# A change to a kernel

A Trainium2 kernel in raw Bass. Each change is traced through the code before it is run; then its result is given, and at the end why.

## The inputs

From the reference program:

~~~python
kernel_name = 'mk_adaln_attn_ffn_d1_seqx_r8_f5a783'
~~~

The reference program's inputs, by name, type and shape:

~~~text
x: float32 [32, 32, 512]
itok_Bx16_0_63: int32 [32, 16]
itok_B_207_1644: int32 [32]
itok_B_14_62: int32 [32]
L0_cond_Wq: float32 [4096, 512]
L0_cond_Wk: float32 [1024, 512]
L0_cond_Wv: float32 [1024, 512]
L0_cond_Wo: float32 [512, 4096]
L0_cond_q_norm_w: float32 [128]
L0_cond_k_norm_w: float32 [128]
L0_cond_k_cache: float32 [64, 32, 8, 128]
L0_cond_v_cache: float32 [64, 32, 8, 128]
L0_attn_Lambda_ri: float32 [64, 2]
L0_attn_p_ri: float32 [64, 2]
L0_attn_q_ri: float32 [64, 2]
L0_attn_Vc_ri: float32 [64, 64, 2]
L0_attn_Ct_ri: float32 [1, 64, 2]
L0_attn_Bp: float32 [64, 1]
L0_attn_D: float32 [1]
L0_attn_log_step: float32 [1]
L0_cond2_W: float32 [512, 512]
L0_cond2_b: float32 [512]
L0_cond2_lora_A: float32 [64, 512, 16]
L0_cond2_lora_B: float32 [64, 512, 16]
L0_ffn_W: float32 [512, 512]
L0_ffn_b: float32 [512]
L0_ffn_Wq: float32 [256, 512]
L0_ffn_Wk: float32 [256, 512]
L0_ffn_A: float32 [8, 16, 512]
L0_ffn_Bm: float32 [8, 512, 16]
~~~

## The kernel

This version passes the check below. Parts that the changes do not touch are left out, as marked.

~~~python
from contextlib import ExitStack
import numpy as np
import concourse.bass as bass
from concourse import mybir
F32 = mybir.dt.float32
F32R = mybir.dt.float32r
I32 = mybir.dt.int32
ALU = mybir.AluOpType
ACT = mybir.ActivationFunctionType
AX = mybir.AxisListType
ds = bass.ds
P = 128
BATCH, SEQ, HID = 32, 32, 512
D, HQ, HK = 128, 32, 8
PAGES, PSIZE, NPP = 64, 32, 16
LC = NPP * PSIZE
LK = LC + SEQ
PRING = 4
HALVES = 2
HB = BATCH // HALVES
HT = HB * SEQ
TILES = HT // P
KC = HID // P
GU = 4
UNITS = HK // GU
NS = GU - 1
NSB = UNITS * NS
SLOTS = 4
NSTATE = 64
RANK, NLORA = 16, 64
EXPERTS, DK = 8, 32
GRP = P // RANK
NGRP = HB // GRP
BLOCKS = 24
PROJ = 12 * TILES
KU = 2 * TILES
NQK = 10 * TILES
LAG = 6
STEPS = HB * HK
QUADS = STEPS // GU
BIG = 2.0 ** 100
MAGIC = 12582912.0
TWO_PI = 2.0 * np.pi
# ... lines 44 to 46 left out
PI_LO = 3.14159250
EPS = 1e-6
POOL_FIRST = 8
SCALE = 1.0 / float(np.sqrt(D))
LORA_SCALING = 2.0
IN_RANGE = "the block table names pages of the cache"
SPLIT = 9
CONST_PARTS = [("ident", P), ("iota", LC), ("invf", D // 2), ("seqpos", 1), ("lmask", GRP * SEQ),
               ("opr", 4), ("opi", 4), ("omr", 4), ("omi", 4)]
CONST_AT = {}
# ... lines 57 to 60 left out
NCONST = _at
# ... lines 62 to 64 left out
    def put(name, a):
        c[:, CONST_AT[name][0]:CONST_AT[name][1]] = a
# ... lines 67 to 81 left out
def build(nc, xT_d, w_d, amat_d, bmT_d, kpages_d, vpages_d, lA_d, lB_d, rows_d, vcT_d, bp_d, dls_d,
          norm_d, bias_d, table_d, lens_d, lens_td, ids_d, const_d, dft_d, out_d):
    kn_d = nc.dram_tensor("k_new", (BATCH, UNITS, D, GU * SEQ), F32, kind="Internal").ap()
    vn_d = nc.dram_tensor("v_new", (BATCH, GU * SEQ, UNITS * D), F32, kind="Internal").ap()
    kp_t = nc.dram_tensor("conv_kernel", (2 * HID,), F32, kind="Internal")
    kp_d = kp_t.ap()
    with ExitStack() as ctx:
        def sb(name, shape, dt=F32):
            return ctx.enter_context(nc.sbuf_tensor(name, shape, dt))
        def sem(name):
            return ctx.enter_context(nc.semaphore(name))
        PS = ctx.enter_context(nc.psum_tensor("PS", [P, 8 * 512], F32))
        def bank(n):
            return PS[:, 512 * n:512 * (n + 1)]
        KSZ, VSZ = (NPP + 1) * HK * PSIZE, 4 * HK * D + UNITS * D
        KVSZ = 18944
        with nc.sbuf_tensor("qo_parts", [P, HB * HQ * SEQ], F32R) as qo_parts, \
                nc.sbuf_tensor("ring_parts", [P, SLOTS * KC * 512], F32R) as ring_parts, \
                nc.sbuf_tensor("kv_parts", [P, KVSZ], F32R) as kv_parts:
# ... lines 101 to 109 left out
        probT = sb("probT", [P, 2, LC])
        mask = sb("mask", [P, 2, LK])
# ... lines 112 to 130 left out
        def con(name):
            a, b = CONST_AT[name]
            return consts[:, a:b]
        ident = con("ident")
        oT = qo[:, :].rearrange("p (b n t) -> p b n t", b=HB, n=HQ)
        oT_lo = qo_parts[:, :].rearrange("p (b n t) -> p b n t", b=HB, n=HQ)
        def slot_lo(n):
            return ring_parts[:, n * 2048:(n + 1) * 2048].rearrange("p (c n) -> p c n", c=KC)
        def slot(n):
            return ring[:, n * 2048:(n + 1) * 2048].rearrange("p (c n) -> p c n", c=KC)
        def prob(n):
            at = 3 * 2048 + (n - 1) * LK
            return prob0[:, :] if n == 0 else ring[:, at:at + LK]
        prob_new = ring[:, 3 * 2048 + 3 * LK:3 * 2048 + 3 * LK + UNITS * P].rearrange("p (u x) -> p u x", u=UNITS)
        def kbuf(u):
            return kv[:, u * KSZ:(u + 1) * KSZ].rearrange("p (j g t) -> p j g t", g=HK, t=PSIZE)
        def kbuf_lo(u):
            return kv_parts[:, u * KSZ:(u + 1) * KSZ].rearrange("p (j g t) -> p j g t", g=HK, t=PSIZE)
        def vbuf(u):
            at = 2 * KSZ + u * VSZ
            return kv[:, at:at + 4 * HK * D].rearrange("p (c n) -> p c n", c=4)
        def vnew(u):
            at = 2 * KSZ + u * VSZ + 4 * HK * D
            return kv[:, at:at + UNITS * D]
# ... lines 155 to 168 left out
        lA = kv[:, 6144:7168].rearrange("p (b c n) -> p b c n", b=HB, c=KC)
        lB = kv[:, 7168:8192].rearrange("p (g n) -> p g n", g=NGRP)
        amat = kv[:, 8192:8704].rearrange("p (c n) -> p c n", c=KC)
        bmT = kv[:, 8704:9216]
        def part(at, n):
            return qo[:, at:at + n]
        uT = part(0, 2048).rearrange("p (c n) -> p c n", c=KC)
        x1T = part(2048, 2048).rearrange("p (c n) -> p c n", c=KC)
        zT = part(4096, 2048).rearrange("p (c n) -> p c n", c=KC)
        outT = part(6144, 2048).rearrange("p (c n) -> p c n", c=KC)
        z_hi = qo_parts[:, 0:2048].rearrange("p (c n) -> p c n", c=KC)
        z_lo = qo_parts[:, 13312:15360].rearrange("p (c n) -> p c n", c=KC)
        last_hi = kv_parts[:, 0:4096].rearrange("p (b c n) -> p b c n", b=2, c=KC)
        inter = part(8192, 512)
# ... lines 183 to 185 left out
        whT = part(11264, 512)
# ... lines 187 to 189 left out
        def scratch(n):
            free[0] += n
            return kv[:, free[0] - n:free[0]]
# ... lines 193 to 207 left out
        S = scratch(32).rearrange("p (r v c) -> p r v c", r=2, v=4)
# ... lines 209 to 221 left out
        w_in = [sem(f"w_in{n}") for n in range(SLOTS)]
# ... lines 223 to 230 left out
        out_done = sem("out_done")
# ... lines 232 to 245 left out
        w_free = sem("w_free")
# ... lines 247 to 287 left out
        u_ready = sem("u_ready")
        u_act = sem("u_act")
        u_dve = sem("u_dve")
        y_ready = sem("y_ready")
        x1_ready = sem("x1_ready")
        inter_ready = sem("inter_ready")
        interm = sem("interm")
        lora_packed = sem("lora_packed")
        z_ready = sem("z_ready")
        z_read = sem("z_read")
        zhi_ready = sem("zhi_ready")
        zlo_ready = sem("zlo_ready")
        lhi_ready = sem("lhi_ready")
        llo_ready = sem("llo_ready")
# ... lines 302 to 310 left out
        o_ready = sem("o_ready")
        out_ready = sem("out_ready")
# ... lines 313 to 317 left out
        NMISC = 3 + 2 + 4
        @block.sync
        def _(sp):
# ... lines 321 to 323 left out
            def load_w(h, n, i=0):
                if n < 4:
                    sp.wait_ge(w_free, h * (BLOCKS // 2) + n + 1)
                elif n < 16:
                    sp.wait_ge(proj_ready, h * PROJ + i * (4 * TILES) + (n - 3) * TILES)
                else:
                    sp.wait_ge(w_free, h * (BLOCKS // 2) + n - 11)
                if n == 20:
                    sp.wait_ge(kp_out, 16)
                    src = bass.AP(kp_t, 1, [[1, P], [P, KC], [1, HID]])
                    sp.dma_start(slot(n % SLOTS), src).then_inc(w_in[n % SLOTS], 16)
                    return
                m = n if n < 20 else n - 1
                src = w_d[ds(i * SLOTS + m, 1), :, :].rearrange("a p n -> (a p) n")
                sp.dma_start(ring[:, (n % SLOTS) * 2048:(n % SLOTS + 1) * 2048], src)\
                    .then_inc(w_in[n % SLOTS], 16)
            def load_x(h):
                sp.dma_start(xA, xT_d[:, h * HT:(h + 1) * HT].rearrange("(c p) t -> p c t", p=P))\
                    .then_inc(x_in, 16)
# ... lines 343 to 350 left out
            with sp.Fori(0, HALVES) as h:
# ... lines 352 to 369 left out
                    def load_page(j):
                        sp.dma_start(kbuf(par)[:, j, :, :].rearrange("p g t -> p (g t)"),
                                     kpages_d[ds(pages[j], 1), :, :].rearrange("a p n -> (a p) n"))\
                            .then_inc(k_in[par], 16)
# ... lines 374 to 412 left out
                sp.dma_start(amat.rearrange("p c n -> p (c n)"), amat_d).then_inc(last_in, 16)
                sp.dma_start(bmT, bmT_d).then_inc(last_in, 16)
                for b in range(HB):
                    which = sp.value_load(ids[0:1, ds(h * HB + b, 1)], min_val=0, max_val=NLORA - 1)
# ... lines 417 to 423 left out
                    load_w(h, n)
                with sp.If(h < 1):
                    sp.dma_start(table[:, :], table_d[:, HB * NPP:]).then_inc(table_in, 16)
                    load_x(1)
                    for n in range(3):
                        load_w(1, n)
                sp.wait_ge(out_ready, KC * (h + 2))
                sp.dma_start(out_d[:, ds(h * HT, HT)].rearrange("(c p) t -> p c t", p=P), outT)\
                    .then_inc(out_done, 16)
                with sp.If(h < 1):
                    load_w(1, 3)
                sp.wait_ge(out_done, 16 * (h + 1))
                sp.sem_inc(half_free, 1)
            sp.wait_ge(out_done, 16 * HALVES)
        @block.gpsimd
        def _(pool):
            with pool.Fori(0, HALVES) as h:
                def lower(n, c, i=0):
                    pool.wait_ge(bhi_ready, h * PROJ + i * (4 * KC) + n * KC + c + 1)
                    pool.sem_inc(pool_past, 1)
                    nc.gpsimd.tensor_tensor(slot_lo(n % SLOTS)[:, c, :], slot(n % SLOTS)[:, c, :],
                                            block_hi[:, (n % 2) * KC + c, :], ALU.subtract)\
                        .then_inc(blo_ready, 1)
# ... lines 447 to 454 left out
                def v_pages(b, n):
                    _, pages = nc.values_load_multi_w_load_instructions(
                        table[0:1, ds(b * NPP, n)],
                        engines=(mybir.EngineType.Pool,), min_val=0, max_val=PAGES - 1,
                        skip_runtime_bounds_check_because=IN_RANGE)
                    return pages
                def load_v(j, page):
                    pool.dma_start(vbuf(0)[32 * (j % 4):32 * (j % 4) + 32, j // 4, :],
                                   vpages_d[ds(page, 1), :, :].rearrange("a p n -> (a p) n"))\
                        .then_inc(vp_in, 16)
                def scale_probs(b, g, early=False):
                    u, a = g // GU, g % GU
                    pool.wait_ge(rinv_ready, h * STEPS + b * HK + g + 1)
                    if a == 0 and not early:
                        pool.wait_ge(new_turned, h * QUADS + b * UNITS + u - 1)
                    pool.sem_inc(pool_past, 1)
                    main, new = prob(g % PRING)[:, 0:LC], prob(g % PRING)[:, LC:LK]
                    nc.gpsimd.tensor_scalar(prob_new[:, u, a * SEQ:(a + 1) * SEQ], new, rinv[:, g:g + 1], 1.0,
                                            ALU.mult, ALU.mult).then_inc(new_scaled, 1)
                    nc.gpsimd.tensor_scalar(main, main, rinv[:, g:g + 1], 1.0, ALU.mult, ALU.mult)\
                        .then_inc(p_ready, 1)
                def lower_keys(b, par, first, last=False):
                    for g in range(HK):
                        s = h * STEPS + b * HK + g
# ... lines 479 to 504 left out
                for head in range(HQ):
                    n, a = head // 4, head % 4
                    pool.wait_ge(whi_ready, h * HQ + head + 1)
                    pool.sem_inc(pool_past, 1)
                    nc.gpsimd.tensor_tensor(slot_lo(n % SLOTS)[:, a, :], slot(n % SLOTS)[:, a, :],
# ... lines 510 to 513 left out
                for n in range(2 * KC):
                    pool.wait_ge(lhi_ready, h * (2 * KC) + n + 1)
                    pool.sem_inc(pool_past, 1)
                    nc.gpsimd.tensor_tensor(slot_lo(2 + n // KC)[:, n % KC, :], slot(2 + n // KC)[:, n % KC, :],
                                            last_hi[:, n // KC, n % KC, :], ALU.subtract)\
                        .then_inc(llo_ready, 1)
        @block.scalar
        def _(act):
# ... lines 522 to 532 left out
            with act.Fori(0, HALVES) as h:
                def upper(n, c, i=0):
                    if c == 0:
                        act.wait_ge(w_in[n % SLOTS], h * (16 * BLOCKS // SLOTS) + i * 16 + 16 * (n // SLOTS + 1))
                        if n >= 2:
                            act.wait_ge(proj_ready, h * PROJ + i * (4 * TILES) + (n - 1) * TILES)
                    nc.scalar.activation(block_hi[:, (n % 2) * KC + c, :], slot(n % SLOTS)[:, c, :], ACT.Copy)\
                        .then_inc(bhi_ready, 1)
                def store_v(col, m):
# ... lines 542 to 547 left out
                    else:
                        act.wait_ge(vn_out[m % 2], h * (32 * KU) + 64 * (2 * col + m // 2))
                    nc.scalar.activation(stage[:, m % 2, :], bank(m), ACT.Copy).then_inc(v_read, 1)
                    act.wait_ge(v_read, h * (2 * TILES) + col * TILES + m + 1)
                    for n in range(4):
# ... lines 553 to 572 left out
                def root(n, dst, src):
                    act.wait_ge(var_ready, 3 * h + n + 1)
                    nc.scalar.activation(dst, src, ACT.Sqrt).then_inc(root_ready, 1)
# ... lines 576 to 590 left out
                def keep_q(n, i=0):
                    q = n - KU
                    act.wait_ge(turned, h * NQK + i * (4 * TILES) + n + 1)
                    m, blk = q % TILES, q // TILES
                    dst = qo[:, m * 4096:(m + 1) * 4096].rearrange("p (b g x) -> p b g x", b=4, g=HK)
                    dst = dst[:, :, i * 4 + blk, :].rearrange("p b (a t) -> p b a t", a=4)
                    nc.scalar.activation(dst, bank(4 + n % 2).rearrange("p (a b t) -> p b a t", a=4, b=4),
                                         ACT.Copy).then_inc(turn_read, 1)
                act.wait_ge(x_in, 16 * (h + 1))
                for c in range(KC):
                    nc.scalar.activation(x_hi[:, c, :], xA[:, c, :], ACT.Copy).then_inc(xhi_ready, 1)
                    upper(0, c)
                for c in range(KC):
# ... lines 604 to 637 left out
                def upper_q(u, at):
                    nc.scalar.activation(q_hi[:, u, :], qo[:, ds(at, NS * D)], ACT.Copy).then_inc(qhi_ready, 1)
                    nc.scalar.activation(q_now[:, u, :], qo[:, ds(at + NS * D, D)], ACT.Copy).then_inc(q_copied, 1)
                def upper_keys(b, par, g):
                    if g == 0:
                        act.wait_ge(k_in[par], h * (136 * HB) + (b - par) * 136 + 272)
                    e = g // GU * NS + g % GU
                    nc.scalar.activation(k_hi[:, e % 2, :].rearrange("p (j t) -> p j t", t=PSIZE),
                                         kbuf(par)[:, :, g, :], ACT.Copy).then_inc(khi_ready, 1)
                def mask_of(b, par):
                    nc.scalar.activation(rq[:, par, :], rowscale[:, ds(b * HK, HK)], ACT.Copy).then_inc(mask_ready, 1)
                    nc.scalar.activation(mask[:, par, 0:LC], con("iota"), ACT.Relu,
                                         bias=lens_b[:, ds(h * HB + b, 1)]).then_inc(mask_ready, 1)
                def spread_new(b, u):
                    act.wait_ge(new_turned, h * QUADS + b * UNITS + u + 1)
                    if not (isinstance(b, int) and b == 0 and u == 0):
                        act.wait_ge(o_done, h * QUADS + b * UNITS + u)
                    act.sem_inc(act_past, 1)
                    for a in range(GU):
                        rows = slice(a * SEQ, (a + 1) * SEQ)
                        nc.scalar.activation(spread[rows, a * P:(a + 1) * P], PS[rows, 2560:2688], ACT.Copy)\
                            .then_inc(spread_ready, 1)
                def keep_o(b, u):
                    act.wait_ge(o_done, h * QUADS + b * UNITS + u + 1)
                    act.sem_inc(act_past, 1)
                    nc.scalar.activation(qo[:, ds(b * (HQ * SEQ) + u * GU * D, GU * D)], bank(6 + u), ACT.Copy)\
                        .then_inc(ot_read, 1)
                def step(b, par, g, first, last=False):
                    s = h * STEPS + b * HK + g
                    if (g + 2) % GU < NS and not (last and g + 2 >= HK):
# ... lines 668 to 705 left out
                for head in range(HQ):
                    n, a = head // 4, head % 4
                    if a == 0:
                        act.wait_ge(w_in[n % SLOTS], h * 96 + 16 * (4 + n // SLOTS))
                    if head >= 4:
                        act.wait_ge(parts_used, h * HQ + head - 2)
                    nc.scalar.activation(whi[:, a, :], slot(n % SLOTS)[:, a, :], ACT.Copy)\
                        .then_inc(whi_ready, 1)
                    nc.scalar.activation(ohi[:, a, :].rearrange("p (b t) -> p b t", b=HB),
                                         oT[:, :, head, :], ACT.Copy).then_inc(ohi_ready, 1)
                    if head == 10:
                        with act.If(h < 1):
                            act.wait_ge(bvec_ready, 1)
                            for v in range(2):
                                nc.scalar.activation(svec[:, 6 + 2 * v, :], bank(7)[:, v * NSTATE:(v + 1) * NSTATE],
                                                     ACT.Copy).then_inc(bvec_copied, 1)
                for c in (3, 2):
                    act.wait_ge(u_ready, 4 * h + 4)
                    nc.scalar.activation(uT[:, c, :], bank(c), ACT.Copy).then_inc(u_act, 1)
                for b in range(2):
                    act.wait_ge(w_in[2 + b], h * 96 + 96)
                    for c in range(KC):
                        nc.scalar.activation(last_hi[:, b, c, :], slot(2 + b)[:, c, :], ACT.Copy)\
                            .then_inc(lhi_ready, 1)
                for c in range(KC):
                    act.wait_ge(z_ready, 4 * h + c + 1)
                    nc.scalar.activation(zT[:, c, :], bank(1 + c), ACT.Identity, bias=bias[:, c:c + 1])\
                        .then_inc(z_read, 1)
                    act.wait_ge(z_read, 4 * h + c + 1)
                    nc.scalar.activation(z_hi[:, c, :], zT[:, c, :], ACT.Copy).then_inc(zhi_ready, 1)
                for m in range(TILES):
                    act.wait_ge(qk_ready, 4 * h + m + 1)
                    nc.scalar.activation(qf[:, m, :], PS[:, 2560 + (m % 2) * 512:2816 + (m % 2) * 512],
                                         ACT.Copy).then_inc(q_read, 1)
                act.wait_ge(shifted, h + 1)
                nc.scalar.activation(small[:, 2, :], small[:, 1, :], ACT.Exp, scale=1.0 / float(np.sqrt(DK)))\
                    .then_inc(exped, 1)
                act.wait_ge(wht_ready, h + 1)
                nc.scalar.activation(whT, bank(4), ACT.Copy).then_inc(wht_read, 1)
        @block.tensor
        def _(pe):
            def transform():
                pe.wait_ge(roots_ready, 1)
                for c in range(4):
                    for r in range(2):
                        mm = nc.tensor.matmul(PS[0:1, 3584:4096], S[:, r, 0, c:c + 1], dft[:, r, c, :],
                                              start=(c == 0 and r == 0), stop=(c == 3 and r == 1))
                mm.then_inc(kern_ready, 1)
            with pe.Fori(0, HALVES) as h:
                def turn(n, i=0):
                    at = h * NQK + i * (4 * TILES) + n
                    pe.wait_ge(rot_ready, at + 1)
                    if n >= 2:
                        pe.wait_ge(turn_read, at - 1)
                    for a in range(4):
                        mm = nc.tensor.transpose(bank(4 + n % 2)[:, a * P:(a + 1) * P],
                                                 rot[:, n % 8, a * D:(a + 1) * D], ident)
                    mm.then_inc(turned, 1)
                def whole_block(n, i=0, after=None):
# ... lines 765 to 767 left out
                    for m in range(TILES):
# ... lines 769 to 789 left out
                        if after is not None and after + m >= 0:
                            turn(after + m, i)
                pe.wait_ge(out_ready, KC * (h + 1))
                whole_block(0)
                with pe.If(h < 1):
# ... lines 795 to 805 left out
                def scores(b, par, g, first):
# ... lines 807 to 813 left out
                    if a == NS:
# ... lines 815 to 818 left out
                        nc.tensor.matmul(PS[:, at + mid:at + LK], q_now[:, u, :], raw[:, SPLIT:NPP + 1, g, :],
                                         start=True, stop=True).then_inc(s_ready, 1)
                        return
                    if a == 0:
# ... lines 823 to 837 left out
                    nc.tensor.matmul(PS[:, at + mid:at + LK], q_lo[:, u, q], hi[:, mid:LK],
                                     start=False, stop=True).then_inc(s_ready, 1)
                def turn_probs(b, g, first):
                    s = h * STEPS + b * HK + g
                    pe.wait_ge(p_ready, s + 1)
                    if not (first and g < 1):
                        pe.wait_ge(pt_main, s)
                    for c in range(4):
                        mm = nc.tensor.transpose(PS[:, 2048 + c * P:2048 + (c + 1) * P],
                                                 prob(g % PRING)[:, c * P:(c + 1) * P], ident)
                        if c == 0 and g == HK - 3:
                            mm.then_inc(k_free, 1)
                    mm.then_inc(pt_ready, 1)
                def turn_new(b, u, first):
                    pe.wait_ge(new_scaled, h * STEPS + b * HK + (u + 1) * GU)
                    if not (first and u == 0):
                        pe.wait_ge(spread_ready, GU * (h * QUADS + b * UNITS + u))
                    nc.tensor.transpose(PS[:, 2560:2688], prob_new[:, u, :], ident).then_inc(new_turned, 1)
                def values(b, par, g, first):
                    s = h * STEPS + b * HK + g
# ... lines 858 to 874 left out
                def values_new(b, par, u, first):
                    if first and u == 0:
                        pe.wait_ge(spread_clear, h + 1)
                    pe.wait_ge(spread_ready, GU * (h * QUADS + b * UNITS + u + 1))
                    nc.tensor.matmul(bank(6 + u), vnew(par)[:, u * D:(u + 1) * D], spread, start=False, stop=True)\
                        .then_inc(o_done, 1)
# ... lines 881 to 907 left out
                pe.wait_ge(ot_read, QUADS * (h + 1))
                for head in range(HQ):
                    n, a = head // 4, head % 4
                    w, o = slot_lo(n % SLOTS)[:, a, :], oT_lo[:, :, head, :]
                    pe.wait_ge(whi_ready, h * HQ + head + 1)
                    pe.wait_ge(ohi_ready, h * HQ + head + 1)
                    for c in range(KC):
                        cs = slice(c * P, (c + 1) * P)
                        mm = nc.tensor.matmul(bank(c), whi[:, a, cs], ohi[:, a, :],
                                              start=(head == 0), stop=False)
                        if c == 0:
                            mm.then_inc(parts_used, 1)
                            pe.wait_ge(wlo_ready, h * HQ + head + 1)
                        nc.tensor.matmul(bank(c), w[:, cs], ohi[:, a, :], start=False, stop=False)
                        if c == 0:
                            pe.wait_ge(olo_ready, h * HQ + head + 1)
                        mm = nc.tensor.matmul(bank(c), whi[:, a, cs], o, start=False,
                                              stop=(head == HQ - 1))
                        if a == 3 and c == 3:
                            mm.then_inc(w_free, 1)
                        elif head == HQ - 1:
                            mm.then_inc(u_ready, 1)
                    if head == 8:
                        with pe.If(h < 1):
                            pe.wait_ge(bpb_ready, 1)
                            nc.tensor.matmul(bank(7)[:, 0:P], bpB, vcT, start=True, stop=True)\
                                .then_inc(bvec_ready, 1)
                    if head == HQ - 5:
                        with pe.If(h < 1):
                            transform()
                pe.wait_ge(w_free, h * (BLOCKS // 2) + 8 + SLOTS)
                pe.sem_inc(u_ready, 1)
                pe.wait_ge(u_act, 2 * h + 2)
                pe.wait_ge(w_in[0], h * 96 + 96)
                for t in range(KC):
                    for c in range(KC - 1, KC - 2 - t, -1):
                        if t == 2 and c == 1:
                            pe.wait_ge(u_dve, 2 * h + 1)
                        if t == 3 and c == 0:
                            pe.wait_ge(u_dve, 2 * h + 2)
                        mm = nc.tensor.matmul(bank(4 + t), slot(0)[:, c, t * P:(t + 1) * P], uT[:, c, :],
                                              start=(c == KC - 1), stop=(c == KC - 1 - t))
                    mm.then_inc(y_ready, 1)
                pe.wait_ge(y_ready, 4 * h + 4)
                pe.sem_inc(w_free, 1)
                pe.wait_ge(lora_packed, NGRP * (h + 1))
                pe.wait_ge(last_in, 48 * (h + 1))
                pe.wait_ge(x1_ready, 4 * h + 4)
                pe.wait_ge(u_dve, 2 * h + 2)
                for r in range(NGRP):
                    for c in range(KC):
                        mm = nc.tensor.matmul(PS[:, 256 * r:256 * (r + 1)],
                                              lA_packed[:, r, c, :],
                                              x1T[:, c, 256 * r:256 * (r + 1)],
                                              start=(c == 0), stop=(c == KC - 1))
                mm.then_inc(inter_ready, 1)
                pe.wait_ge(w_in[1], h * 96 + 96)
                for o in range(KC):
                    for c in range(KC):
                        nc.tensor.matmul(bank(1 + o), slot(1)[:, c, o * P:(o + 1) * P], x1T[:, c, :],
                                         start=(c == 0), stop=False)
                    if o == 0:
                        pe.wait_ge(interm, h + 1)
                    for r in range(NGRP):
                        mm = nc.tensor.matmul(PS[:, 512 * (1 + o) + 256 * r:512 * (1 + o) + 256 * (r + 1)],
                                              lB[:, r, o * P:(o + 1) * P], inter[:, 256 * r:256 * (r + 1)],
                                              start=False, stop=(r == NGRP - 1))
                    mm.then_inc(z_ready, 1)
                pe.wait_ge(z_ready, 4 * h + 4)
                pe.sem_inc(w_free, 1)
                pe.wait_ge(z_read, 4 * h + 4)
                pe.wait_ge(zhi_ready, 4 * h + 4)
                pe.wait_ge(zlo_ready, 4 * h + 4)
                pe.wait_ge(llo_ready, h * (2 * KC) + KC)
                for m in range(TILES):
                    if m >= 2:
                        pe.wait_ge(prod_ready, 4 * h + m - 1)
                    ms = slice(m * P, (m + 1) * P)
                    for c in range(KC):
                        nc.tensor.matmul(bank(5 + m % 2), z_hi[:, c, ms], last_hi[:, 0, c, :],
# ... lines 988 to 993 left out
                    for c in range(KC):
                        mm = nc.tensor.matmul(bank(7)[:, m * P:(m + 1) * P], zT[:, c, m * P:(m + 1) * P],
                                              amat[:, c, :], start=(c == 0), stop=(c == KC - 1))
                mm.then_inc(hid_ready, 1)
                pe.wait_ge(hid_ready, h + 1)
                pe.sem_inc(w_free, 1)
                pe.wait_ge(llo_ready, (h + 1) * (2 * KC))
                for o in range(KC):
                    os = slice(o * P, (o + 1) * P)
                    for c in range(KC):
                        nc.tensor.matmul(bank(o), last_hi[:, 1, c, os], z_hi[:, c, :], start=(c == 0), stop=False)
                        nc.tensor.matmul(bank(o), last_hi[:, 1, c, os], z_lo[:, c, :], start=False, stop=False)
                        mm = nc.tensor.matmul(bank(o), slot_lo(3)[:, c, os], z_hi[:, c, :],
                                              start=False, stop=False)
                mm.then_inc(w_free, 1)
                pe.wait_ge(wh_ready, h + 1)
                for m in range(TILES):
                    mm = nc.tensor.transpose(bank(4)[:, m * P:(m + 1) * P], wh[:, m * P:(m + 1) * P], ident)
                mm.then_inc(wht_ready, 1)
                pe.wait_ge(wht_read, h + 1)
                for o in range(KC):
                    nc.tensor.matmul(bank(o), bmT[:, o * P:(o + 1) * P], whT, start=False, stop=True)\
                        .then_inc(o_ready, 1)
        @block.vector
        def _(dve):
            V = nc.vector
            count = [0]
            def link(ins):
                count[0] += 1
                ins.then_inc(own, 1)
                dve.wait_ge(own, count[0])
# ... lines 1025 to 1046 left out
            def steps():
                link(V.tensor_scalar(bpB, ident[0:NSTATE, :], 0.0, bp, ALU.mult, ALU.add))
                dve.sem_inc(bpb_ready, 1)
                dve.wait_ge(gain_ready, 1)
                link(V.tensor_scalar(gain[:, 1:2], gain[:, 0:1], 2.0, None, ALU.mult))
                link(V.tensor_scalar(gm[:, 0, :], con("omr"), gain[:, 1:2], None, ALU.mult))
                link(V.tensor_scalar(gm[:, 1, :], con("omi"), gain[:, 1:2], None, ALU.mult))
            def denominators():
                def row(v):
                    return svec[:, v, :].unsqueeze(1).to_broadcast([P, 4, NSTATE])
                def col(a):
                    return a.unsqueeze(2).to_broadcast([P, 4, NSTATE])
# ... lines 1059 to 1074 left out
                def xs(v):
                    return svec[:, v:v + 2, :].unsqueeze(2).to_broadcast([P, 2, 2, NSTATE])
                def ys(v):
                    return svec[:, v:v + 2, :].unsqueeze(1).to_broadcast([P, 2, 2, NSTATE])
# ... lines 1079 to 1085 left out
            def vb(r):
                return vv[:, r].unsqueeze(2).to_broadcast([P, 4, 4, NSTATE])
            def ib(r):
                return inv[:, r].unsqueeze(1).to_broadcast([P, 4, 4, NSTATE])
            def sums_re():
                link(V.tensor_tensor(big1, vb(0), ib(0), ALU.mult))
                link(V.tensor_tensor(big2, vb(1), ib(1), ALU.mult))
                link(V.tensor_tensor(big1, big1, big2, ALU.subtract))
                link(V.tensor_reduce(S[:, 0], big1, AX.X, ALU.add))
            def sums_im():
                link(V.tensor_tensor(big1, vb(0), ib(1), ALU.mult))
                link(V.tensor_tensor(big2, vb(1), ib(0), ALU.mult))
                link(V.tensor_tensor(big1, big1, big2, ALU.add))
                link(V.tensor_reduce(S[:, 1], big1, AX.X, ALU.add))
            def cmul(o, a, b):
                link(V.tensor_tensor(cx[:, o], a[0], b[0], ALU.mult))
                link(V.tensor_tensor(cx[:, 22], a[1], b[1], ALU.mult))
                link(V.tensor_tensor(cx[:, o], cx[:, o], cx[:, 22], ALU.subtract))
                link(V.tensor_tensor(cx[:, o + 1], a[0], b[1], ALU.mult))
                link(V.tensor_tensor(cx[:, 22], a[1], b[0], ALU.mult))
                link(V.tensor_tensor(cx[:, o + 1], cx[:, o + 1], cx[:, 22], ALU.add))
            def c2(o):
                return (cx[:, o], cx[:, o + 1])
            def sv(v):
                return (S[:, 0, v], S[:, 1, v])
            one_plus = (con("opr"), con("opi"))
            def inverse():
                cmul(0, one_plus, sv(3))
                link(V.tensor_scalar(cx[:, 0], cx[:, 0], 1.0, None, ALU.add))
                link(V.tensor_tensor(cx[:, 2], cx[:, 0], cx[:, 0], ALU.mult))
                link(V.tensor_tensor(cx[:, 3], cx[:, 1], cx[:, 1], ALU.mult))
                link(V.tensor_tensor(cx[:, 2], cx[:, 2], cx[:, 3], ALU.add))
                link(V.reciprocal(cx[:, 3], cx[:, 2]))
                link(V.tensor_tensor(cx[:, 4], cx[:, 0], cx[:, 3], ALU.mult))
                link(V.scalar_tensor_tensor(cx[:, 5], cx[:, 1], -1.0, cx[:, 3], ALU.mult, ALU.mult))
            def at_roots():
                cmul(6, one_plus, sv(2))
                cmul(8, sv(1), c2(4))
                cmul(10, c2(8), c2(6))
                link(V.tensor_tensor(S[:, 0, 0], S[:, 0, 0], cx[:, 10], ALU.subtract))
                link(V.tensor_tensor(S[:, 1, 0], S[:, 1, 0], cx[:, 11], ALU.subtract))
            with dve.Fori(0, HALVES) as h:
# ... lines 1128 to 1134 left out
                def wn(kind, lo):
                    return normw[:, kind, lo:lo + H2].unsqueeze(1).to_broadcast([P, TILES, H2])
# ... lines 1137 to 1144 left out
                def unit(n, kind, m, i=0):
# ... lines 1146 to 1164 left out
                    V.tensor_tensor(rot[:, n % 8, :], rot[:, n % 8, :], bank(6 + n % 2), ALU.add)\
                        .then_inc(k_added if n < KU else rot_ready, 1)
                def inverse_roots(n, total, r0, r1, r2, out):
                    V.tensor_scalar(r0, total, 1.0 / D, EPS, ALU.mult, ALU.add).then_inc(var_ready, 1)
# ... lines 1169 to 1181 left out
                def norm_keys(blk):
                    dve.wait_ge(sq_done, NQK * h + TILES * (blk + 1))
                    inverse_roots(blk, ss[:, blk, :], *(rstd[:, v, :] for v in range(4)))
                    dve.wait_ge(k_added, KU * h + TILES * (blk + 1))
                    for m in range(TILES):
                        r3 = rot[:, (4 * blk + m) % 8, :].rearrange("p (a x) -> p a x", a=4)
                        V.tensor_tensor(r3, r3, rstd[:, 3, 4 * m:4 * m + 4].unsqueeze(2)
                                        .to_broadcast([P, 4, D]), ALU.mult).then_inc(rot_ready, 1)
                def norm_rows():
                    dve.wait_ge(sq_done, NQK * (h + 1))
                    inverse_roots(2, qstat[0], qstat[0], qstat[1], qstat[2], qstat[3])
                    from_tokens = qstat[3].rearrange("p (a g m) -> p a m g", a=4, g=HK)
                    to_rows = rowscale[:, :].rearrange("p (m q g) -> p m q g", m=TILES, q=4)
                    for a in range(4):
                        for q in range(4):
                            V.tensor_copy(to_rows[a * SEQ:(a + 1) * SEQ, :, q, :],
                                          from_tokens[q * SEQ:(q + 1) * SEQ, a, :, :]).then_inc(row_ready, 1)
                    dve.wait_ge(row_ready, 16 * (h + 1))
                    dve.sem_inc(dve_past, 1)
# ... lines 1201 to 1209 left out
                def lower_q(u, at):
                    V.tensor_tensor(q_lo[:, u, :], qo[:, at], q_hi[:, u, :], ALU.subtract).then_inc(qlo_ready, 1)
                dve.wait_ge(qhi_ready, h * (QUADS + 1) + 1)
                lower_q(0, slice(0, NS * D))
                def step(b, par, g, first):
# ... lines 1215 to 1227 left out
                    if not (first and g < 2):
                        dve.wait_ge(pt_ready, s - 1)
                        if not (first and g < 4):
                            dve.wait_ge(pv_done, s - 3)
                        V.tensor_copy(probT[:, g % 2, :], bank(4)).then_inc(pt_main, 1)
                    if g < HK:
                        dve.wait_ge(exp_done, s + 1)
# ... lines 1235 to 1254 left out
                def lower(head):
                    o, hi = oT[:, :, head, :], ohi[:, head % 4, :].rearrange("p (b t) -> p b t", b=HB)
                    dve.wait_ge(ohi_ready, h * HQ + head + 1)
                    V.tensor_tensor(oT_lo[:, :, head, :], o, hi, ALU.subtract).then_inc(olo_ready, 1)
                with dve.If(h < 1):
# ... lines 1260 to 1280 left out
                with dve.If(h < 1):
                    dve.wait_ge(kern_ready, 1)
                    V.memset(krow[:, 0:HID], 0.0).then_inc(krow_ready, 1)
                    V.tensor_copy(krow[:, HID:2 * HID], PS[0:1, 3584:4096]).then_inc(krow_ready, 1)
                    dve.wait_ge(krow_ready, 2)
                    V.tensor_scalar(krow[:, HID:HID + 1], krow[:, HID:HID + 1], dls[0:1, 0:1], None, ALU.add)\
                        .then_inc(krow_ready, 1)
                for c in (1, 0):
                    dve.wait_ge(u_ready, 4 * h + 4)
                    V.tensor_copy(uT[:, c, :], bank(c)).then_inc(u_dve, 1)
                dve.wait_ge(lora_in, 16 * 2 * HB * (h + 1))
                dve.wait_ge(last_in, 48 * (h + 1))
                for g in range(NGRP):
                    V.tensor_copy(lA_packed[:, g, :, :].rearrange("p c (b r) -> p b c r", b=GRP),
                                  lA[:, g * GRP:(g + 1) * GRP, :, :]).then_inc(lora_packed, 1)
                for t in range(KC):
                    dve.wait_ge(y_ready, 4 * h + t + 1)
                    V.tensor_tensor(x1T[:, t, :], bank(4 + t), xD[:, t, :], ALU.add).then_inc(x1_ready, 1)
                dve.wait_ge(inter_ready, h + 1)
                V.tensor_tensor(inter.rearrange("p (r n) -> p r n", r=NGRP),
                                bank(0).rearrange("p (r n) -> p r n", r=NGRP),
                                con("lmask").unsqueeze(1).to_broadcast([P, NGRP, GRP * SEQ]), ALU.mult)\
                    .then_inc(interm, 1)
                for c in range(KC):
                    dve.wait_ge(zhi_ready, 4 * h + c + 1)
                    V.tensor_tensor(z_lo[:, c, :], zT[:, c, :], z_hi[:, c, :], ALU.subtract).then_inc(zlo_ready, 1)
                for m in range(TILES):
                    dve.wait_ge(q_read, 4 * h + m + 1)
# ... lines 1309 to 1313 left out
                def bc(a):
                    return a.unsqueeze(2).to_broadcast([P, TILES, EXPERTS])
# ... lines 1316 to 1336 left out
                for o in range(KC):
                    dve.wait_ge(o_ready, 4 * h + o + 1)
                    V.scalar_tensor_tensor(outT[:, o, :], bank(o), bias[:, KC + o:KC + o + 1], x1T[:, o, :],
                                           ALU.add, ALU.add).then_inc(out_ready, 1)
def kernel(**inputs):
    import concourse.bacc as bacc
    from concourse.bass_utils import run_bass_kernel_spmd
    a = {k: np.asarray(v) for k, v in inputs.items()}
    def chunked(w):
        return w.T.reshape(-1, P, w.shape[0]).transpose(1, 0, 2)
    def blocks(w):
        return np.stack([chunked(w[n:n + 512]).reshape(P, -1) for n in range(0, w.shape[0], 512)])
# ... lines 1349 to 1382 left out
    for name, v in arrays.items():
        v = np.ascontiguousarray(v)
        feed[f"in_{name}"] = v
        args.append(nc.dram_tensor(f"in_{name}", v.shape, mybir.dt.from_np(v.dtype),
                                   kind="ExternalInput").ap())
    out = nc.dram_tensor("out", (HID, BATCH * SEQ), F32, kind="ExternalOutput").ap()
# ... lines 1389 to 1392 left out
~~~

## The check

Each version is built for the chip and then run in the instruction-level simulator with its race detector on. The run must end, and the outputs must be finite and agree with the reference within bounds. A version can fail by a data race, a semaphore race, a deadlock, NaN or inf, wrong values, a read of memory that it has not written, or a refusal by the build. The simulator fills memory that was never written with NaN and refuses most reads of bytes that still belong to an earlier tile.

## Change 1, to the kernel above

~~~diff
--- before.py
+++ after.py
@@ -427,14 +427,14 @@
                     load_x(1)
                     for n in range(3):
                         load_w(1, n)
-                sp.wait_ge(out_ready, KC * (h + 2))
-                sp.dma_start(out_d[:, ds(h * HT, HT)].rearrange("(c p) t -> p c t", p=P), outT)\
-                    .then_inc(out_done, 16)
+                for o in range(KC):
+                    sp.wait_ge(out_ready, KC * (h + 1) + o + 1)
+                    sp.dma_start(out_d[o * P:(o + 1) * P, ds(h * HT, HT)], outT[:, o, :]).then_inc(out_done, 16)
                 with sp.If(h < 1):
                     load_w(1, 3)
-                sp.wait_ge(out_done, 16 * (h + 1))
+                sp.wait_ge(out_done, 16 * KC * (h + 1))
                 sp.sem_inc(half_free, 1)
-            sp.wait_ge(out_done, 16 * HALVES)
+            sp.wait_ge(out_done, 16 * KC * HALVES)
         @block.gpsimd
         def _(pool):
             with pool.Fori(0, HALVES) as h:
@@ -720,7 +720,7 @@
                                 nc.scalar.activation(svec[:, 6 + 2 * v, :], bank(7)[:, v * NSTATE:(v + 1) * NSTATE],
                                                      ACT.Copy).then_inc(bvec_copied, 1)
                 for c in (3, 2):
-                    act.wait_ge(u_ready, 4 * h + 4)
+                    act.wait_ge(u_ready, 4 * h + KC - c)
                     nc.scalar.activation(uT[:, c, :], bank(c), ACT.Copy).then_inc(u_act, 1)
                 for b in range(2):
                     act.wait_ge(w_in[2 + b], h * 96 + 96)
@@ -911,22 +911,23 @@
                     w, o = slot_lo(n % SLOTS)[:, a, :], oT_lo[:, :, head, :]
                     pe.wait_ge(whi_ready, h * HQ + head + 1)
                     pe.wait_ge(ohi_ready, h * HQ + head + 1)
-                    for c in range(KC):
+                    order = range(KC) if head < HQ - 1 else range(KC - 1, -1, -1)
+                    for k, c in enumerate(order):
                         cs = slice(c * P, (c + 1) * P)
                         mm = nc.tensor.matmul(bank(c), whi[:, a, cs], ohi[:, a, :],
                                               start=(head == 0), stop=False)
-                        if c == 0:
+                        if k == 0:
                             mm.then_inc(parts_used, 1)
                             pe.wait_ge(wlo_ready, h * HQ + head + 1)
                         nc.tensor.matmul(bank(c), w[:, cs], ohi[:, a, :], start=False, stop=False)
-                        if c == 0:
+                        if k == 0:
                             pe.wait_ge(olo_ready, h * HQ + head + 1)
                         mm = nc.tensor.matmul(bank(c), whi[:, a, cs], o, start=False,
                                               stop=(head == HQ - 1))
-                        if a == 3 and c == 3:
+                        if head == HQ - 1:
+                            mm.then_inc(u_ready, 1)
+                        elif a == 3 and k == 3:
                             mm.then_inc(w_free, 1)
-                        elif head == HQ - 1:
-                            mm.then_inc(u_ready, 1)
                     if head == 8:
                         with pe.If(h < 1):
                             pe.wait_ge(bpb_ready, 1)
@@ -935,12 +936,15 @@
                     if head == HQ - 5:
                         with pe.If(h < 1):
                             transform()
-                pe.wait_ge(w_free, h * (BLOCKS // 2) + 8 + SLOTS)
-                pe.sem_inc(u_ready, 1)
-                pe.wait_ge(u_act, 2 * h + 2)
+                pe.wait_ge(u_ready, 4 * h + 4)
+                pe.sem_inc(w_free, 1)
                 pe.wait_ge(w_in[0], h * 96 + 96)
                 for t in range(KC):
                     for c in range(KC - 1, KC - 2 - t, -1):
+                        if t == 0:
+                            pe.wait_ge(u_act, 2 * h + 1)
+                        if t == 1 and c == 2:
+                            pe.wait_ge(u_act, 2 * h + 2)
                         if t == 2 and c == 1:
                             pe.wait_ge(u_dve, 2 * h + 1)
                         if t == 3 and c == 0:
@@ -950,10 +954,22 @@
                     mm.then_inc(y_ready, 1)
                 pe.wait_ge(y_ready, 4 * h + 4)
                 pe.sem_inc(w_free, 1)
+                def cond(o):
+                    for c in range(KC):
+                        pe.wait_ge(x1_ready, 4 * h + c + 1)
+                        nc.tensor.matmul(bank(1 + o), slot(1)[:, c, o * P:(o + 1) * P], x1T[:, c, :],
+                                         start=(c == 0), stop=False)
+                def cond_lora(o):
+                    for r in range(NGRP):
+                        mm = nc.tensor.matmul(PS[:, 512 * (1 + o) + 256 * r:512 * (1 + o) + 256 * (r + 1)],
+                                              lB[:, r, o * P:(o + 1) * P], inter[:, 256 * r:256 * (r + 1)],
+                                              start=False, stop=(r == NGRP - 1))
+                    mm.then_inc(z_ready, 1)
+                pe.wait_ge(w_in[1], h * 96 + 96)
+                pe.wait_ge(u_dve, 2 * h + 2)
+                cond(0)
                 pe.wait_ge(lora_packed, NGRP * (h + 1))
                 pe.wait_ge(last_in, 48 * (h + 1))
-                pe.wait_ge(x1_ready, 4 * h + 4)
-                pe.wait_ge(u_dve, 2 * h + 2)
                 for r in range(NGRP):
                     for c in range(KC):
                         mm = nc.tensor.matmul(PS[:, 256 * r:256 * (r + 1)],
@@ -961,24 +977,29 @@
                                               x1T[:, c, 256 * r:256 * (r + 1)],
                                               start=(c == 0), stop=(c == KC - 1))
                 mm.then_inc(inter_ready, 1)
-                pe.wait_ge(w_in[1], h * 96 + 96)
-                for o in range(KC):
-                    for c in range(KC):
-                        nc.tensor.matmul(bank(1 + o), slot(1)[:, c, o * P:(o + 1) * P], x1T[:, c, :],
-                                         start=(c == 0), stop=False)
-                    if o == 0:
-                        pe.wait_ge(interm, h + 1)
-                    for r in range(NGRP):
-                        mm = nc.tensor.matmul(PS[:, 512 * (1 + o) + 256 * r:512 * (1 + o) + 256 * (r + 1)],
-                                              lB[:, r, o * P:(o + 1) * P], inter[:, 256 * r:256 * (r + 1)],
-                                              start=False, stop=(r == NGRP - 1))
-                    mm.then_inc(z_ready, 1)
+                cond(1)
+                pe.wait_ge(interm, h + 1)
+                cond_lora(0)
+                cond_lora(1)
+                for o in range(2, KC):
+                    cond(o)
+                    cond_lora(o)
                 pe.wait_ge(z_ready, 4 * h + 4)
                 pe.sem_inc(w_free, 1)
+                def last(o, c):
+                    os = slice(o * P, (o + 1) * P)
+                    nc.tensor.matmul(bank(o), last_hi[:, 1, c, os], z_hi[:, c, :], start=(c == 0), stop=False)
+                    nc.tensor.matmul(bank(o), last_hi[:, 1, c, os], z_lo[:, c, :], start=False, stop=False)
+                    return nc.tensor.matmul(bank(o), slot_lo(3)[:, c, os], z_hi[:, c, :], start=False, stop=False)
+                pe.wait_ge(llo_ready, (h + 1) * (2 * KC))
+                pe.wait_ge(zhi_ready, 4 * h + 1)
+                pe.wait_ge(zlo_ready, 4 * h + 1)
+                pe.wait_ge(z_read, 4 * h + 3)
+                for o in range(KC):
+                    last(o, 0)
                 pe.wait_ge(z_read, 4 * h + 4)
                 pe.wait_ge(zhi_ready, 4 * h + 4)
                 pe.wait_ge(zlo_ready, 4 * h + 4)
-                pe.wait_ge(llo_ready, h * (2 * KC) + KC)
                 for m in range(TILES):
                     if m >= 2:
                         pe.wait_ge(prod_ready, 4 * h + m - 1)
@@ -997,23 +1018,25 @@
                 mm.then_inc(hid_ready, 1)
                 pe.wait_ge(hid_ready, h + 1)
                 pe.sem_inc(w_free, 1)
-                pe.wait_ge(llo_ready, (h + 1) * (2 * KC))
-                for o in range(KC):
-                    os = slice(o * P, (o + 1) * P)
-                    for c in range(KC):
-                        nc.tensor.matmul(bank(o), last_hi[:, 1, c, os], z_hi[:, c, :], start=(c == 0), stop=False)
-                        nc.tensor.matmul(bank(o), last_hi[:, 1, c, os], z_lo[:, c, :], start=False, stop=False)
-                        mm = nc.tensor.matmul(bank(o), slot_lo(3)[:, c, os], z_hi[:, c, :],
-                                              start=False, stop=False)
-                mm.then_inc(w_free, 1)
+                def combine(o):
+                    nc.tensor.matmul(bank(o), bmT[:, o * P:(o + 1) * P], whT, start=False, stop=True)\
+                        .then_inc(o_ready, 1)
+                for o in range(2):
+                    for c in range(1, KC):
+                        last(o, c)
                 pe.wait_ge(wh_ready, h + 1)
                 for m in range(TILES):
                     mm = nc.tensor.transpose(bank(4)[:, m * P:(m + 1) * P], wh[:, m * P:(m + 1) * P], ident)
                 mm.then_inc(wht_ready, 1)
+                for c in range(1, KC):
+                    last(2, c)
                 pe.wait_ge(wht_read, h + 1)
-                for o in range(KC):
-                    nc.tensor.matmul(bank(o), bmT[:, o * P:(o + 1) * P], whT, start=False, stop=True)\
-                        .then_inc(o_ready, 1)
+                for o in range(3):
+                    combine(o)
+                for c in range(1, KC):
+                    mm = last(3, c)
+                mm.then_inc(w_free, 1)
+                combine(3)
         @block.vector
         def _(dve):
             V = nc.vector
@@ -1286,7 +1309,7 @@
                     V.tensor_scalar(krow[:, HID:HID + 1], krow[:, HID:HID + 1], dls[0:1, 0:1], None, ALU.add)\
                         .then_inc(krow_ready, 1)
                 for c in (1, 0):
-                    dve.wait_ge(u_ready, 4 * h + 4)
+                    dve.wait_ge(u_ready, 4 * h + KC - c)
                     V.tensor_copy(uT[:, c, :], bank(c)).then_inc(u_dve, 1)
                 dve.wait_ge(lora_in, 16 * 2 * HB * (h + 1))
                 dve.wait_ge(last_in, 48 * (h + 1))
~~~

### Trace

1. Hunks in order.
 - SP: one store of `outT` becomes four stores of `outT[:, o, :]`; touches `out_ready` and `out_done` (now 64 per half).
 - ACT: `uT` copies for c = 3, 2 wait on `u_ready` 4h+1 and 4h+2 instead of 4h+4.
 - PE, head loop: head 31 walks banks 3, 2, 1, 0; its four closing matmuls increment `u_ready`; `w_free` is no longer incremented there.
 - PE: wait on `u_ready` 4h+4, then `sem_inc(w_free, 1)`; finer `u_act` waits.
 - PE: `cond`, `cond_lora` split out; banks 0 to 4, `x1_ready`, `interm`.
 - PE: `last(o, 0)` moved early, into banks 0 to 3; remaining `last` calls and `combine` interleaved at the end.
 - DVE: `uT` copies for c = 1, 0 wait on `u_ready` 4h+3 and 4h+4.

2. Output stores. PE starts a half on `out_ready` >= KC*(h+1), which is 4 at h = 0, so a base of 4 exists. DVE adds one per o in order 0..3. The stores wait for 5, 6, 7, 8 at h = 0 and 9..12 at h = 1, each value meaning that its own chunk is written. Four DMAs share `out_done`, yet the printed waits ask only for the totals 64 and 128, which all increments are needed to reach. `outT[:, o, :]` is 128 x 512 and the DRAM slice `out_d[o*P:(o+1)*P, ds(h*HT, HT)]` is 128 x 512. This hunk closes.

3. Counts of `w_free`. Before: blocks 0..7 of the output weight gave 8 increments, then y, z, hid and the last matmul, 12 per half. After: heads 3, 7, ..., 27 give 7 and the `sem_inc` gives the eighth, still 12. `load_w(h, 23)` waits for h*12+12, which with the base of 4 is the eighth. It comes after `pe.wait_ge(u_ready, 4 * h + 4)`, when all head 31 matmuls are complete, so slot 3 is free. Matmuls complete in program order according to the Trainium skill's TensorE page, so the increment of head 27 precedes the `sem_inc`. No mixed order remains.

4. Counts of `u_ready`. Head 31 gives 1 for bank 3, 2 for bank 2, 3 for bank 1, 4 for bank 0. ACT at c = 3 waits for 4h+1, at c = 2 for 4h+2; DVE at c = 1 for 4h+3, at c = 0 for 4h+4. Each bank is read only after its own closing matmul, while PE writes another bank. The PSUM side is ordered and no bank is shared.

5. The SBUF side of the same copies: does anything still read the bytes that `uT` takes? `uT = part(0, 2048)` is `qo[:, 0:2048]`, with chunk c at 512c..512c+511. The operand of the heads is `oT_lo = qo_parts[:, :].rearrange("p (b n t) -> p b n t", b=HB, n=HQ)`, whose element (b, n, t) is at 1024b + 32n + t. For head 31: b = 0 is at 992..1023, b = 1 is at 2016..2047, b = 2 begins at 3040.
 Chunk 3 of `uT` spans 1536..2047 and contains 2016..2047. Chunk 1 spans 512..1023 and contains 992..1023. Chunks 2 and 0 hold only heads 0..15 of b = 1 and b = 0.

6. Are `qo` and `qo_parts` the same bytes? The line that makes `qo` is left out. `qo_parts` is 16384 fp32, 65536 B per partition; `ring_parts` is 32768 B; `kv_parts` is 75776 B; together 174080 B. A second copy of all three would be 348160 B, above the 224 KiB of a partition that the SBUF page of the Trainium skill gives. The `with` that holds the three parts is closed before the later allocations, and `z_hi` and `uT` are used as reuses of one region. `qo_parts` is a float32r tensor at the same address as `qo`.

7. Run head 31 at h = 0 with k = 0, c = 3: PE issues `whi * ohi`, `w * ohi`, then `mm = nc.tensor.matmul(bank(c), whi[:, a, cs], o, ...)` with `then_inc(u_ready, 1)`, bringing `u_ready` to 1. PE goes on with k = 1, 2, 3, and each trip again issues the third matmul with `o = oT_lo[:, :, 31, :]` as the moving operand, so it reads 2016..2047 three more times.
 ACT, on `act.wait_ge(u_ready, 4 * h + KC - c)` = 1, issues `nc.scalar.activation(uT[:, c, :], bank(c), ACT.Copy)` with c = 3, which writes 1536..2047. Its earlier work on head 31 (`whi`, `ohi`) is already finished, since PE waited for both, so it is free to start.

8. Does another wait hold ACT or PE? Between the closing matmul of bank 3 and that of bank 0, PE has no wait on `u_act`; the first is after the loop. ACT waits on nothing but `u_ready` >= 1. The write of chunk 3 and the reads of `o` for banks 2, 1 and 0 are therefore unordered. In the old code `u_ready` >= 4h+4 came only after all head 31 matmuls and closed exactly this.

9. DVE has the same shape: at `u_ready` >= 4h+3 it writes `uT[:, 1, :]`, 512..1023, while the bank 0 matmul still reads `o` at 992..1023. Chunk 2 hits only heads 0..15, whose readers are complete; chunk 0 comes after all four. So two of the four copies conflict.

10. Weight-side reads: `whi` and `slot_lo(3)` are not written by these copies. `parts_used` still rises once per head at k = 0, and the waits for `wlo_ready` and `olo_ready` are before the first use at k = 0. These close.

11. Conditioning. `cond(0)` writes bank 1 after `u_dve` 2h+2 and, earlier, `u_act` 2h+2, so banks 0..3 are evacuated; `cond(3)` writes bank 4 after `x1_ready` 4h+4, reached inside `cond(0)`. The `inter` matmuls write bank 0; `interm` is waited for before either `cond_lora`. `lB` is covered by `last_in`. Closes.

12. Early `last(o, 0)`. Banks 1..3 were read by ACT at z chunks 0..2, covered by `z_read` >= 4h+3; bank 0 was read by DVE, covered by `interm`. Chunk 0 of `z_hi` and `z_lo` is covered by the waits of 4h+1, and `llo_ready` covers `slot_lo(3)`. `start` is true only at c = 0 and each o has its own bank. The router products use banks 5, 6, 7 and the transposes bank 4 after `z_read` 4h+4. The last `w_free` increment is on `last(3, 3)`, the last reader of slot 3. `combine` runs 0, 1, 2, 3, matching DVE. No deadlock shows, since ACT reaches `lhi_ready` and `z_read` without needing `last`.

13. Weighing: counts, banks and the reordered tail hold together. The overlap of `uT` chunks 3 and 1 with head 31 of `oT_lo` is unordered on every schedule, and the ACT write against the PE read of columns 2016..2047 is met first, in half 0. Overwritten operands could also spoil values, but the race detector would speak before a comparison. The forecast is a data race in SBUF.

Verdict before the run: it fails with a data race (chance of passing: 4 in 100).

### Result

The version read memory that it had not written, or went out of bounds.

~~~text
RuntimeError: Attempt to read data for sbuf tensor qo_parts (id: 6) accessed memory that's potentially conflicting with
  - qo (line 90, 
~~~

## Trying a fix

Steps 5 to 9 found this: the refused `qo_parts` read against `qo` (message cut after line 90) fits `oT_lo` of head 31. Every `o` matmul must precede the first `u_ready` increment. ACT's `last_hi` writes also lost the 4h+4 wait; `whi`/`ohi` likely share those bytes.

~~~diff
--- before.py
+++ after.py
@@ -723,4 +723,5 @@
                     act.wait_ge(u_ready, 4 * h + KC - c)
                     nc.scalar.activation(uT[:, c, :], bank(c), ACT.Copy).then_inc(u_act, 1)
+                act.wait_ge(u_ready, 4 * h + 4)
                 for b in range(2):
                     act.wait_ge(w_in[2 + b], h * 96 + 96)
@@ -920,13 +921,15 @@
                             mm.then_inc(parts_used, 1)
                             pe.wait_ge(wlo_ready, h * HQ + head + 1)
-                        nc.tensor.matmul(bank(c), w[:, cs], ohi[:, a, :], start=False, stop=False)
+                        if head < HQ - 1:
+                            nc.tensor.matmul(bank(c), w[:, cs], ohi[:, a, :], start=False, stop=False)
                         if k == 0:
                             pe.wait_ge(olo_ready, h * HQ + head + 1)
-                        mm = nc.tensor.matmul(bank(c), whi[:, a, cs], o, start=False,
-                                              stop=(head == HQ - 1))
-                        if head == HQ - 1:
-                            mm.then_inc(u_ready, 1)
-                        elif a == 3 and k == 3:
+                        mm = nc.tensor.matmul(bank(c), whi[:, a, cs], o, start=False, stop=False)
+                        if head < HQ - 1 and a == 3 and k == 3:
                             mm.then_inc(w_free, 1)
+                    if head == HQ - 1:
+                        for c in order:
+                            nc.tensor.matmul(bank(c), w[:, c * P:(c + 1) * P], ohi[:, a, :],
+                                             start=False, stop=True).then_inc(u_ready, 1)
                     if head == 8:
                         with pe.If(h < 1):
~~~

All four `o` products of head 31 now precede the closing matmuls, which read only `w` and `ohi`, so no `uT` copy meets a read of `oT_lo`. Counts of `u_ready` and `w_free` stay the same. ACT's added wait needs only PE increments that wait for none of its `uT` or `last_hi` copies. The sums of head 31 merely change order. The main risk is a second fault in the rearranged tail, where left-out lines hide some operands. Chance of passing: 82 in 100.

The patched version passed the check.

The pass bears out that head 31's `o` reads caused the refusal and shows that the reordered sums stay within bounds; nothing was run on a chip. The added ACT wait comes after both of ACT's `uT` copies and so does not delay them. The patch cures the fault. It gives up overlap: the first `u_ready` increment of head 31 follows nine of its twelve matmuls, formerly three. "Every `o` matmul must precede" holds only while `uT` stays in `qo` and the first increment releases the copy of chunk 3 or chunk 1; a first increment that released chunk 2 or chunk 0 would meet no operand of head 31 in `oT_lo`. The added ACT wait rests partly on a guess about `whi` and `ohi`, and no run tested it alone.

## Why change 1 failed

The rule is the check's own: most reads of bytes that belong to another tile's write are refused, this matmul's read of `qo_parts` among them. Before the change, the wait for `4 * h + 4` kept both conflicting copies, and the `last_hi` copies after them, behind every head 31 matmul.

A chip would be exposed too: the failing code orders nothing between write and read, and the overview page of the Trainium skill calls such access a real hazard. Matmuls could take `uT` values as operands; that harm itself was not run.

The trace in hindsight. Steps 5 to 9 reach the real cause. Step 13 went wrong: "the race detector would speak before a comparison". It weighed the race only against wrong values and left out the simulator's refusal of bytes that belong to another tile. Step 6 had already shown that write and read go by two names over the same columns, which pointed to that refusal before the run.

Step 10 looked only at the `uT` copies. The next ACT work, the `last_hi` copies of b = 0 into `kv_parts`, lost the same wait: ACT passes at `u_ready` 4h+2, and `w_in[2]` at h*96+96 needs no `w_free` above h*12+11, reached by head 27. Whether live operands lie there depends on unprinted lines, but the lost order was visible. The patched version restores it.

Step 11 credits `lB` to `last_in`. More likely `lora_in`, with its `2 * HB` loads, covers it, by way of `lora_packed`; the order holds.

To carry over. When a wait for a whole group of matmuls becomes one per bank, check that the early SBUF destinations, and the engine's next writes, either avoid the operands the remaining matmuls still read or are ordered after the last of those reads. If write and read use two tensor names over the same bytes, expect the ownership refusal as well as a race.
